# A change to a kernel

A Trainium2 kernel in raw Bass. Each change is traced through the code before it is run; then its result is given, and at the end why.

## The inputs

The reference program's inputs, by name, type and shape:

~~~text
x: float32 [32, 128, 1024]
ctx_4096: float32 [32, 128, 1024]
L0_xattn_Wq: float32 [128, 128]
L0_xattn_bq: float32 [128]
L0_xattn_Wk: float32 [128, 128]
L0_xattn_bk: float32 [128]
L0_xattn_Wv: float32 [128, 128]
L0_xattn_bv: float32 [128]
L0_xattn_Wo: float32 [128, 128]
L0_xattn_bo: float32 [128]
L0_xattn_gn_w: float32 [128]
L0_xattn_gn_b: float32 [128]
L1_xattn_Wq: float32 [1024, 1024]
L1_xattn_Aq: float32 [1024, 16]
L1_xattn_Bq: float32 [16, 1024]
L1_xattn_Wk: float32 [1024, 256]
L1_xattn_Ak: float32 [1024, 16]
L1_xattn_Bk: float32 [16, 256]
L1_xattn_Wv: float32 [1024, 256]
L1_xattn_Av: float32 [1024, 16]
L1_xattn_Bv: float32 [16, 256]
L1_xattn_Wo: float32 [1024, 1024]
L1_xattn_Ao: float32 [1024, 16]
L1_xattn_Bo: float32 [16, 1024]
~~~

## The kernel

This version passes the check below. Parts that the changes do not touch are left out, as marked.

~~~python
from contextlib import ExitStack
import concourse.bass as bass
from concourse import mybir
F32 = mybir.dt.float32
F32R = mybir.dt.float32r
BF16 = mybir.dt.bfloat16
ALU = mybir.AluOpType
ACT = mybir.ActivationFunctionType
AX_X = mybir.AxisListType.X
P = 128
BANK = 512
DMA = 16
def xattn_two_layers(nc, x, ctx_4096, Wq0, bq0, Wk0, bk0, Wv0, bv0, Wo0, bo0, gn_w, gn_b,
                     Wq, Aq, Bq, Wk, Ak, Bk, Wv, Av, Bv, Wo, Ao, Bo, out):
    B, E, L = x.shape
# ... lines 16 to 18 left out
    NC = HID // P
    HALF = HID // 2
    H0, D0 = 8, E // 8
    NH, HD = 32, HID // 32
    NKV = KV // HD
    GROUP = NH // NKV
    GQ = P // HD
    NQ = NKV // GQ
    HEADS = GQ * GROUP
    RING = 3
    HALVES = B * NQ
    GB = 4
    NG = B // GB
    PAIRS = B // 2
    PRODUCTS = 7
# ... lines 34 to 39 left out
    with ExitStack() as ctx:
# ... lines 41 to 55 left out
        q_dram = scratch("q_dram", (HALVES, P, 2, GROUP * P))
        lse_dram = scratch("lse_dram", (NG, P, 2, P))
        v_dram = scratch("v_dram", (B, P, KV))
        wo_dram = scratch("wo_dram", (4, P, GROUP, BANK))
# ... lines 60 to 93 left out
        columns = sb("columns", [P, 5])
        bq_col, bv_col, bo_col, gnw_col, gnb_col = (columns[:, i:i + 1] for i in range(5))
# ... lines 96 to 122 left out
        SCORE_ROWS, STACK_ROWS, LSE_ROWS = slice(0, 3 * HD), slice(0, 3 * HD + 2), slice(3 * HD, 3 * HD + 2)
        BOTH_ROWS, THIRD_ROWS = slice(0, 2 * HD), slice(2 * HD, 3 * HD)
        PIECE = 2 * GROUP * BANK * 4
# ... lines 126 to 130 left out
        q_stack = [sb(f"q_stack{i}", [3 * HD + 2, GQ, GROUP, P], F32R) for i in range(RING)]
# ... lines 132 to 135 left out
        op = {0: sb("op0", [P, 2, GROUP, P], F32R)}
        last_place = at[0]
        op[1] = sb("op1", [P, 2, GROUP, P], F32R)
        maxes = sb("maxes", [P, GB * GB * NQ, GQ, GROUP])
        sums = sb("sums", [P, GB * GB * NQ, GQ, GROUP])
# ... lines 141 to 150 left out
        def tile_at(name, place, dtype=F32):
            at[0] = place
            return sb(name, [P, GROUP, BANK], dtype)
        w_blk = [tile_at(f"w_blk{i}", block_place[i]) for i in range(4)]
        w_sum = {m: tile_at(f"w_sum{m}", place) for m, place in sum_place.items()}
# ... lines 156 to 158 left out
        wo = [[tile_at(f"wo{m}_{part}", place[m], F32R) for part, place in enumerate((hi_place, lo_place))]
              for m in range(PRODUCTS)]
        at[0] = hT_place + PIECE
        for m in range(2, 6):
            op[m] = sb(f"op{m}", [P, 2, GROUP, P], F32R)
# ... lines 164 to 166 left out
        h_blk = [sb(f"h_blk{i}", [P, BANK]) for i in range(2)]
        lse_rows = sb("lse_rows", [P, 1, 2, P])
        at[0] = q_place + 4 * 2 * GB * 2 * P
        op[6] = sb("op6", [P, 2, GROUP, P], F32R)
        h_blk += [sb(f"h_blk{i}", [P, BANK]) for i in (2, 3)]
# ... lines 172 to 177 left out
        S = {n: ctx.enter_context(nc.semaphore(n)) for n in (
# ... lines 179 to 186 left out
            "st1_mm", "dev", "nm", "st2", "st2_mm", "ve", "pow", "gsc", "gbi", "h", "kv_mm",
            "kv", "kv_keys", "kT_mm", "kT_hi", "kT", "h_out0", "h_out1", "kv_out0", "kv_out1", "stack_ones",
            "h_in0", "h_in1", "hT_mm", "hT_hi", "hT_lo", "q_mm", "q_hi", "q_lo", "q_out0", "q_out1",
            *(f"score_in{i}" for i in range(4)),
            "score_keys0", "score_keys1", *(f"again_in{i}" for i in range(4)), "rows_in0", "rows_in1", "v_in0", "v_in1", "sc_mm", "max", "neg", "exp",
            "ln", "lse", "lse_mm", "lse_hi", "lse_lo", "lse_out0", "lse_out1", "lse_out2", "lse_out3",
            "st_mm", "st_exp", "pv_mm", "c", "comb", "op_hi", "op_lo", "o_mm", "kept", "o",
            "wo_in0", "wo_in1", "wo_in2", "wo_in3", "wo_hi", "wo_lo", "wo_mix",
            "h_blk0", "h_blk1", "h_blk2", "h_blk3", "out0", "out1", "out2", "out3")}
        CONST = {n: i + 1 for i, n in enumerate((
            "zero_kv", "ident_zero", "mask_zero", "ident", "above", "mask", "ones", "avg", "zero_q", "zero_o"))}
        units = [("kv", c, 0) for c in range(NC)]
        units += [("q", c, half) for c in range(NC) for half in range(2)]
        units += [("o", *of) for c in range(GROUP) for of in ((c, 0), (c, 1), (c + GROUP, 1), (c + GROUP, 0))]
        N_UNITS = len(units)
        FIRST_Q, FIRST_O = NC, NC + 2 * NC
        def units_of(b):
            if b < 2:
                return ()
            if b < 5:
                return (FIRST_Q + b - 2,)
            if b < 7:
# ... lines 209 to 214 stand in the diff
            if n < FIRST_O:
                return DMA * ((n - FIRST_Q) // 2 + 1)
            return DMA * NC + DMA * GQ * ((n - FIRST_O) // 2 + 1)
        def raw_piece(n):
            return wkv_raw[:, units[n][1], :] if n < FIRST_Q else w_raw[raw_of(n)][:]
        def prep_parts(n):
            m, c, half = units[n]
            raw = raw_piece(n)
            if m == "kv":
                return raw, wkv_hi[:, c, :], wkv_lo[:, c, :]
            hi, lo = (wq[:, half * GROUP:(half + 1) * GROUP, part, c, :].rearrange(
                "p j (g d) -> p g j d", g=GQ) for part in range(2))
            return raw.rearrange("p (g j d) -> p g j d", g=GQ, j=GROUP), hi, lo
        def raw_out(n):
            return DMA * ((n - FIRST_O) // 2 + 1)
        factors = {"kv": ((Ak, 0, Bk, 0), (Av, R, Bv, KV)), "q": ((Aq, 0, Bq, 0),), "o": ((Ao, 0, Bo, 0),)}
        LORA_IN = {"kv": 8 * DMA, "q": 4 * DMA, "o": 11 * DMA}
        LORA_AT = {"kv": 0, "q": 2, "o": 4}
        small_uses = [(("lora", m, h), "lora_aT", LORA_AT[m] + h + 1) for m in ("kv",) for h in range(2)]
        small_uses += [(("prep", n), "prep_merged", n + 1) for n in range(NC)]
        for b in range(1, B):
# ... lines 236 to 238 left out
            small_uses += [(("prep", n), "prep_merged", n + 1) for n in units_of(b)[-1:]]
# ... lines 240 to 244 left out
        for b in range(B):
            for n in units_of(b)[:-1]:
# ... lines 247 to 253 left out
        END = QUERY_SLOTS + STEP * PAIRS
# ... lines 255 to 261 left out
        SCORE_UNITS = HALVES * GROUP
        score_slot, score_at, log_slot, log_steps = {}, {}, {}, set()
        rest = 0
        for w in range(FIRST_SCORES, END):
# ... lines 266 to 268 left out
            if chunk < len(LOG_GROUPS) and n >= GB * NQ * GROUP * (LOG_GROUPS[chunk][-1] + 1):
# ... lines 270 to 272 left out
                elif i == 0:
                    log_slot[chunk] = w + 7
                    log_steps.add(pair)
# ... lines 276 to 279 left out
            elif w < QUERY_SLOTS:
# ... lines 281 to 305 left out
        turn_freed = {}
        last_in = {}
        for i in range(2 * B):
            turn_freed[i] = last_in.get(turn_bank(i), -1) + 1
            last_in[turn_bank(i)] = i
        def score_half(n):
            group, of = divmod(n // GQ, GB * NQ)
            q, b = divmod(of, GB)
            return NQ * (GB * group + b) + q
        def score_bank(n):
            return bank(5 + n % 3 if score_slot[n] < LAST_EARLY else 6 + n % 2)
        EARLY_SCORES = sum(w < LAST_EARLY for w in score_slot.values())
        score_freed = {}
        last_in = {}
        for n in range(SCORE_UNITS):
            where = 5 + n % 3 if n < EARLY_SCORES else 6 + n % 2
            score_freed[n] = last_in.get(where, -1) + 1
            last_in[where] = n
        def again_bank(n):
            return bank(4 + n % 2)
        def out_bank(pair, m):
            if pair == PAIRS - 1 and m > 2:
# ... lines 328 to 333 stand in the diff
        last_in = {}
        for n in range(SCORE_UNITS):
            score_place[n] = n % 8 if score_slot[n - n % 2] < FIRST_STACK_LAST else n % GROUP
            place_freed[n] = last_in.get(score_place[n], -1) + 1
            last_in[score_place[n]] = n
        TWO_STACKS = sum(score_slot[n - n % 2] < FIRST_STACK_LAST for n in score_slot)
        def place_in(n):
            return 2 * DMA * (sum(score_place[e] == score_place[n] for e in range(0, n, 2)) + 1)
        def again_stack(k):
            return q_stack[2 - k % 2]
        def queries_out(k):
            b, q = divmod(k, NQ)
            return (NC * (b // GB) + GROUP * q + GROUP) // 2 - 1
        WO_LOADS = {QUERY_SLOTS + w: i for i, w in enumerate((-31, -28, -23, -18))}
        WO_UPPER = {}
        for m, halves in enumerate(((-24, -23), (-11, -10), (-7, -6), (-3, -2), (0, 1), (4, 5), (8, 9))):
            for half, w in enumerate(halves):
                WO_UPPER.setdefault(QUERY_SLOTS + w, []).append((m, half))
        WO_LOWER = {}
        for m, halves in enumerate(((-18, -17), (-8, -7), (-4, -3), (-2, -1), (6, 7), (8, 9), (10, 11))):
            for half, w in enumerate(halves):
                WO_LOWER.setdefault(QUERY_SLOTS + w, []).append((m, half))
# ... lines 356 to 365 left out
        for n in range(0, HALVES * GQ, 2):
            if n >= 2 * GQ:
                w = again_slot(n + 1 - 2 * GQ) + 1
            elif n >= GQ:
# ... lines 370 to 380 left out
        def log_columns(chunk):
            first = LOG_GROUPS[chunk][0] % GB * GB * NQ
            return slice(first, first + GB * NQ * len(LOG_GROUPS[chunk]))
        def hT_tile(i):
            b, half = divmod(i, 2)
            return [hT[(b // GB + 1) % 2][:, b % GB // 2, part, GROUP * half:GROUP * (half + 1), b % 2 * P:(b % 2 + 1) * P]
                    for part in range(2)]
        def turned(i):
            return bank(turn_bank(i)).rearrange("p (c n) -> p c n", c=GROUP)
# ... lines 390 to 393 left out
        def tensor_program(pe):
# ... lines 395 to 411 left out
            def stack_lora(m, half):
                pe.wait_ge(S[f"lora_stack_{m}"], 3)
                if m != "kv" and half == 1:
                    pe.wait_ge(S["lora_aT"], LORA_AT[m] + 1)
                ps = small_bank("lora", m, half)
                for c in range(4):
                    t = pe.transpose(ps[:, c * P:(c + 1) * P], lora_a3[m][:, 4 * half + c, :], ident[:])
                t.then_inc(S["lora_turn"], 1)
# ... lines 420 to 440 left out
            def gram_products(b):
# ... lines 442 to 444 left out
                if units_of(b - 1)[:-1]:
                    pe.wait_ge(S["prep_merged"], units_of(b - 1)[0] + 1)
                if b - 1 in STACKED:
                    pe.wait_ge(S["lora_aT"], LORA_AT[STACKED[b - 1]] + 2)
# ... lines 449 to 454 left out
            def kv_products(b, chunks):
                for c in chunks:
# ... lines 457 to 521 left out
            def turn_h(i):
# ... lines 523 to 525 left out
                elif i < 2:
                    pe.wait_ge(S["yT_lo"], 2 * B)
                elif turn_bank(i) == 3:
# ... lines 529 to 533 left out
                for c in range(GROUP):
                    m = pe.transpose(bank(turn_bank(i))[:, c * P:(c + 1) * P],
                                     h_in[b % 2][:, (GROUP * half + c) * P:(GROUP * half + c + 1) * P], ident[:])
                m.then_inc(S["hT_mm"], 1)
            def project_first(w):
# ... lines 539 to 545 left out
                for c in range(quarter % 2 * GROUP, quarter % 2 * GROUP + GROUP):
                    for part, of in ((0, 0), (1, 0), (0, 1)):
                        m = pe.matmul(bank(u)[:, 2 * both * P:2 * (both + 1) * P], wq[:, u, part, c, :], hT[1][:, both, of, c, :],
                                      start=c == 0 and part == 0 and of == 0, stop=c == NC - 1 and of == 1)
                if both and quarter % 2:
                    m.then_inc(S["q_mm"], 1)
            def project_q(w):
# ... lines 553 to 557 left out
                for c in (2 * quarter, 2 * quarter + 1):
                    for part, of in ((0, 0), (1, 0), (0, 1)):
                        m = pe.matmul(bank(u % 2).rearrange("p (a n) -> p a n", a=2), wq[:, block, part, c, :],
                                      hT[(group + 1) % 2][:, :, of, c, :],
                                      start=c == 0 and part == 0 and of == 0, stop=c == NC - 1 and of == 1)
                if quarter == 3:
                    m.then_inc(S["q_mm"], 1)
            def project_o(pair, m, part):
                done = READS * pair
                if part == 0:
                    pe.wait_ge(S["op_lo"], PRODUCTS * pair + m + 1)
                    if pair == 0:
                        pe.wait_ge(S["wo_lo"], 2 * (m + 1))
                    if m == 0:
                        if pair:
                            pe.wait_ge(S["o"], done - 4)
                        else:
                            pe.wait_ge(S["hT_lo"], 2 * B)
                    elif m == 1:
                        if pair:
                            pe.wait_ge(S["o"], done - 1)
                        else:
                            pe.wait_ge(S["q_lo"], NC * NG - 1)
                    elif m == 2:
                        if pair:
                            pe.wait_ge(S["o"], done)
                        else:
                            pe.wait_ge(S["q_lo"], NC * NG)
                    elif pair == PAIRS - 1:
                        if m < 5:
                            pe.wait_ge(S["st_exp"], HALVES * GQ)
                        else:
                            pe.wait_ge(S["exp"], GQ * SCORE_UNITS)
                    elif m == 3:
                        pe.wait_ge(S["o"], done + 2)
                    elif m < 6:
# ... lines 594 to 603 stand in the diff
                k, g = divmod(n, GQ)
                place = score_place[n]
                if n == 0:
                    pe.wait_ge(S["h"], B)
                    pe.wait_ge(S["kT"], B)
                    pe.wait_ge(S["ve"], B)
                if g == 0:
                    pe.wait_ge(S[f"score_keys{k % 2}"], 2 * DMA * (k // 2 + 1))
                if n % 2 == 0:
                    pe.wait_ge(S[f"score_in{place // 2}"], place_in(n))
                if score_freed[n]:
                    pe.wait_ge(S["exp"], GQ * score_freed[n])
                for j in range(GROUP):
                    m = pe.matmul(score_bank(n)[:, j * P:(j + 1) * P], q_stack[place // GQ][SCORE_ROWS, g, j, :],
                                  k_stack[SCORE_ROWS, k % 2, g, :], start=True, stop=True)
                m.then_inc(S["sc_mm"], 1)
            def turn_log(chunk):
                before = sum(len(groups) for groups in LOG_GROUPS[:chunk])
                columns = log_columns(chunk)
                pe.wait_ge(S["lse"], chunk + 1)
                if chunk >= 2:
                    pe.wait_ge(S["c"], sum(w <= log_slot[chunk] + LOG_TURN for w in context_at))
                elif chunk:
# ... lines 627 to 629 left out
                for i in range(len(LOG_GROUPS[chunk])):
                    first = columns.start + i * GB * NQ
# ... lines 632 to 666 left out
            for half in range(2):
                stack_lora("kv", half)
# ... lines 669 to 690 left out
            for b in range(1, B):
# ... lines 692 to 698 left out
                if b in STACKED:
                    stack_lora(STACKED[b], 0)
# ... lines 701 to 704 left out
                for n in units_of(b)[:-1]:
# ... lines 706 to 710 left out
                if b in STACKED:
                    stack_lora(STACKED[b], 1)
# ... lines 713 to 721 left out
                for n in units_of(b)[-1:]:
# ... lines 723 to 727 left out
            for w in range(END):
# ... lines 729 to 734 left out
                elif w < QUERY_SLOTS:
# ... lines 736 to 753 left out
        def scalar_program(act):
            def stack_lora(m, half):
                act.wait_ge(S["lora_turn"], LORA_AT[m] + half + 1)
                act.copy(lora_aT[m][:, half * BANK:(half + 1) * BANK], small["lora", m, half]).then_inc(S["lora_hi"], 1)
# ... lines 758 to 768 left out
            def prep_round(n):
                raw, hi, lo = prep_parts(n)
                if n == FIRST_Q:
                    act.wait_ge(S["lora_b_lo"], 2)
                    act.wait_ge(S["lora_aT"], LORA_AT["q"] + 2)
                    act.wait_ge(S["wkv_lo_pool"], NC // 2)
                    act.wait_ge(S["wkv_lo_dve"], NC // 2)
                act.wait_ge(S["prep_merged"], n + 1)
                act.copy(hi, raw).then_inc(S["prep_hi"], 1)
            def out_hi(m, half):
                of = slice(2 * half, 2 * half + 2)
# ... lines 780 to 785 left out
                act.copy(wo[m][0][:, of, :], wo_raw[m][:, of, :]).then_inc(S["wo_hi"], 1)
# ... lines 787 to 823 left out
            def evacuate_n1(b):
                if b:
                    act.wait_ge(S["mix_mm"], b)
                act.wait_ge(S["n1_mm"], b + 1)
                act.copy(n1[:], small["n1", b][:, 0:P]).then_inc(S["n1"], 1)
# ... lines 829 to 851 left out
            def exponents(n):
# ... lines 853 to 858 left out
                for j in range(GROUP):
# ... lines 860 to 862 left out
            def logarithms(chunk):
                part = sums[:, log_columns(chunk), :, :].rearrange("p h g j -> p (h g j)")
                act.wait_ge(S["exp"], GQ * GROUP * GB * NQ * (LOG_GROUPS[chunk][-1] + 1))
# ... lines 866 to 875 left out
            def evacuate_context(k):
                if k == 0:
                    act.wait_ge(S["hT_mm"], 2 * B)
                if k >= 4:
                    act.wait_ge(S["comb"], 4 * (k // 4 - 1) + (1, 4, 3, 2)[k % 4])
                    act.wait_ge(S["op_lo"], PRODUCTS * (k // 4 - 1) + (5, 6, 4, 7)[k % 4])
                    if k % 4 == 2:
                        act.wait_ge(S["o"], READS * (k // 4 - 1) + 3)
                act.wait_ge(S["pv_mm"], k + 1)
                act.copy(c_sb[:, k % 4, :], bank(3)).then_inc(S["c"], 1)
            def keep_product(pair):
                act.wait_ge(S["op_lo"], PRODUCTS * pair + 4)
                act.wait_ge(S["o_mm"], PRODUCTS * pair + 1)
                act.copy(c_sb[:, 2, :], out_bank(pair, 0)).then_inc(S["kept"], 1)
# ... lines 890 to 893 left out
            for half in range(2):
                stack_lora("kv", half)
# ... lines 896 to 899 left out
            prep_round(0)
            begin_gram(0)
            turn_layer0()
            prep_round(1)
            prep_round(2)
            split_x(0)
            softmax0(0)
            prep_round(3)
            evacuate_n1(0)
            prep_round(4)
            round_mix(0)
            round_yT(1, 0)
            prep_round(5)
            round_yT(1, 1)
            prep_round(6)
            prep_round(7)
            sum_y(1)
            evacuate_kv(0)
            for b in range(1, B):
                last = b == B - 1
                if b == 1:
                    begin_gram(b)
                    split_x(b)
                else:
                    split_x(b)
                    begin_gram(b)
                scale_bias(b)
                if b in STACKED:
                    stack_lora(STACKED[b], 0)
                if b - 1 in STACKED:
                    round_factor(STACKED[b - 1])
                if units_of(b - 1) and units_of(b - 1)[-1] < FIRST_O:
                    prep_round(units_of(b - 1)[-1])
                round_yT(b + 1, 0)
                softmax0(b)
                if last:
# ... lines 936 to 944 stand in the diff
                if last:
                    round_hT(2)
# ... lines 947 to 954 stand in the diff
            for w in range(END + 1):
                for n in again_at.get(w - 1, ()):
                    probabilities(n)
                if w - 1 in context_at:
                    evacuate_context(context_at[w - 1])
                pair, i = step_of(w)
                if 0 <= pair < PAIRS and i == 2:
                    keep_product(pair)
                if w - 1 in turn_at and turn_at[w - 1] < 8:
                    round_hT(turn_at[w - 1])
                if w == 4:
                    write_h(B - 1)
                for part in WO_UPPER.get(w, ()):
                    out_hi(*part)
                if w in log_at:
                    logarithms(log_at[w])
                if w in score_at:
                    exponents(score_at[w])
        def vector_program(dve):
            def stack_lora(m, half):
                ps = small["lora", m, half]
                dst = lora_aT[m][:, half * BANK:(half + 1) * BANK]
                dve.wait_ge(S["lora_hi"], LORA_AT[m] + half + 1)
                dve.tensor_tensor(dst[32:64, :], ps[32:64, :], f32(dst[32:64, :]), ALU.subtract).then_inc(S["lora_aT"], 1)
            def rest_factor(m, half):
                of = slice(half * BANK, (half + 1) * BANK)
                dve.wait_ge(S["lora_b_hi"], 2 + (m == "o"))
                dve.tensor_tensor(lora_b[m][64:96, of], lora_b3[m][64:96, of], f32(lora_b[m][64:96, of]),
                                  ALU.subtract).then_inc(S["lora_b_lo"], 1)
# ... lines 984 to 989 left out
            def prep_merge(n):
# ... lines 991 to 997 left out
                dve.scalar_tensor_tensor(raw, small["prep", n], LORA_SCALE, raw, ALU.mult, ALU.add).then_inc(S["prep_merged"], 1)
            def begin_gram(b):
# ... lines 1000 to 1002 left out
                dve.tensor_tensor(gram[:], bank(3)[:, 0:P], gram_mixed[:], ALU.add).then_inc(S["gram_h"], 1)
            def finish_gram(b):
                dve.wait_ge(S["gram_h"], b + 1)
                dve.wait_ge(S["gram_turn"], b + 1)
                dve.tensor_tensor(gram[:], small["gram", b][:, 0:P], gram[:], ALU.add).then_inc(S["gram"], 1)
            def evacuate_t1(b):
                dve.wait_ge(S["ysum"], b + 1)
                dve.wait_ge(S["t1_mm"], b + 1)
                dve.scalar_tensor_tensor(t1[:], bqk[:, 1, :], y_sum[:, b % 2:b % 2 + 1], small["t1", b][:, 0:P],
                                         ALU.mult, ALU.add).then_inc(S["t1"], 1)
            def partition_stats(b):
# ... lines 1014 to 1020 left out
                dve.tensor_scalar(st, mv[:, 0:1], xbias, None, ALU.add).then_inc(S["st"], 1)
            def deviation(b):
# ... lines 1023 to 1027 left out
                dve.tensor_scalar(st2, dev, dev, mv[:, 1:2], ALU.mult, ALU.add).then_inc(S["st2"], 1)
            def norm_factors(b):
# ... lines 1030 to 1032 left out
                dve.tensor_scalar(ve, small["st2", b][:, 0:1], EPS, None, ALU.add).then_inc(S["ve"], 1)
            def norm_scale(b):
# ... lines 1035 to 1038 left out
                dve.tensor_scalar(gbi, nm, gsc, gnb_col, ALU.mult, ALU.add).then_inc(S["gbi"], 1)
            def softmax0_begin(b):
# ... lines 1041 to 1045 left out
                dve.scalar_tensor_tensor(att[:], small["s", b][:, 0:P], SCORE0, score_bias[:],
                                         ALU.mult, ALU.add).then_inc(S["s_sb"], 1)
# ... lines 1048 to 1056 left out
            def add_mix(b):
                ps = small["mix", b]
                dve.wait_ge(S["mix_mm"], b + 1)
                dve.tensor_tensor(mix[:], ps[:, 0:P], ident[:], ALU.add).then_inc(S["mix"], 1)
                dve.tensor_tensor(xbias, ps[:, P:P + 1], bo_col, ALU.add).then_inc(S["xbias"], 1)
# ... lines 1062 to 1080 left out
            def split_q(u):
                pair, of = divmod(u, 2)
                hi, lo = (q_part[pair % 2][:, part, :, of, :] for part in range(2))
# ... lines 1084 to 1089 left out
                if pair >= 2 and of == 0:
# ... lines 1091 to 1095 left out
            def maxima(n):
# ... lines 1097 to 1103 left out
                dve.tensor_reduce(largest, score_bank(n).rearrange("p (j t) -> p j t", j=GROUP), AX_X,
# ... lines 1105 to 1109 left out
            def log_sums(chunk):
                part, top = (t[:, log_columns(chunk), :, :].rearrange("p h g j -> p (h g j)") for t in (sums, maxes))
                dve.wait_ge(S["max"], GROUP * GB * NQ * (LOG_GROUPS[chunk][-1] + 1))
                dve.wait_ge(S["ln"], chunk + 1)
                dve.scalar_tensor_tensor(top, part, 1.0 / SCORE1, top, ALU.mult, ALU.add).then_inc(S["lse"], 1)
            def log_split(chunk):
# ... lines 1116 to 1121 left out
                elif chunk:
# ... lines 1123 to 1127 left out
            def out_lo(m, half):
                of = slice(2 * half, 2 * half + 2)
# ... lines 1130 to 1132 left out
                dve.tensor_tensor(wo[m][1][:, of, :], wo_raw[m][:, of, :], f32(wo[m][0][:, of, :]),
                                  ALU.subtract).then_inc(S["wo_lo"], 1)
            def split_op(pair, m):
# ... lines 1136 to 1141 left out
                if pair:
                    dve.wait_ge(S["o_mm"], PRODUCTS * (pair - 1) + m + 1)
                elif m == 1:
                    dve.wait_ge(S["lse_out1"], DMA)
                elif m == 6:
                    dve.wait_ge(S["q_out1"], 2 * DMA * NC * NG // 4)
                elif m:
                    dve.wait_ge(S["q_mm"], NC * NG)
                dve.tensor_scalar(op_part(m, 0), tile, 1.0, None, ALU.mult).then_inc(S["op_hi"], 1)
                dve.wait_ge(S["op_hi"], PRODUCTS * pair + m + 1)
                dve.tensor_tensor(op_part(m, 1), tile, f32(op_part(m, 0)), ALU.subtract).then_inc(S["op_lo"], 1)
            def combine(pair, which):
                a11, a12, a21, a22 = (c_sb[:, i, :] for i in range(4))
                if which == 1:
                    dve.wait_ge(S["c"], 4 * pair + 4)
                    dve.wait_ge(S["op_lo"], PRODUCTS * pair + 1)
                    dve.tensor_tensor(a11, a11, a21, ALU.subtract).then_inc(S["comb"], 1)
                elif which == 2:
                    if pair == 0:
                        dve.wait_ge(S["q_out0"], 2 * DMA * NC * NG // 4)
                    else:
                        dve.wait_ge(S["o"], READS * (pair - 1) + 9)
                    dve.wait_ge(S["comb"], 4 * pair + 1)
                    dve.tensor_tensor(s2_sb[:], a22, a11, ALU.subtract).then_inc(S["comb"], 1)
                elif which == 3:
                    dve.wait_ge(S["comb"], 4 * pair + 2)
                    dve.tensor_tensor(a21, a21, a22, ALU.add).then_inc(S["comb"], 1)
                else:
                    dve.wait_ge(S["op_lo"], PRODUCTS * pair + 2)
                    dve.wait_ge(S["comb"], 4 * pair + 3)
                    dve.tensor_tensor(a12, a12, s2_sb[:], ALU.subtract).then_inc(S["comb"], 1)
            def add_out(pair, which):
                def to(block, *terms):
                    dve.tensor_tensor(block[:], *terms, ALU.add).then_inc(S["o"], 1)
                done, products = READS * pair, PRODUCTS * pair
                m1, m2, m3, m4, m5, m6 = (out_bank(pair, m) for m in range(1, PRODUCTS))
                dve.wait_ge(S["o_mm"], products + {1: 1, 2: 2, 3: 3, 4: 3, 5: 4, 6: 4, 7: 5, 8: 5, 9: 5, 10: 6, 11: 7}[which])
                if which == 1:
                    dve.wait_ge(S["h_blk0"], DMA * (pair + 1))
                    dve.wait_ge(S["kept"], pair + 1)
                    to(h_blk[0], c_sb[:, 2, :], h_blk[0][:])
                elif which == 2:
                    dve.wait_ge(S["o"], done + 1)
                    to(h_blk[0], m1, h_blk[0][:])
                elif which == 3:
                    dve.wait_ge(S["op_lo"], products + 3)
                    dve.wait_ge(S["comb"], 4 * (pair + 1))
                    to(s2_sb, m2, c_sb[:, 2, :])
                elif which == 4:
                    dve.wait_ge(S["h_blk1"], DMA * (pair + 1))
                    dve.wait_ge(S["o"], done + 3)
                    to(h_blk[1], s2_sb[:], h_blk[1][:])
                elif which == 5:
                    dve.wait_ge(S["h_blk2"], DMA * (pair + 1))
                    to(h_blk[2], m3, h_blk[2][:])
                elif which == 6:
                    dve.wait_ge(S["o"], done + 4)
                    to(h_blk[1], m3, h_blk[1][:])
                elif which == 7:
                    dve.wait_ge(S["o"], done + 4)
                    to(s2_sb, m4, s2_sb[:])
                elif which == 8:
                    dve.wait_ge(S["o"], done + 7)
                    to(h_blk[2], s2_sb[:], h_blk[2][:])
                elif which == 9:
                    dve.wait_ge(S["h_blk3"], DMA * (pair + 1))
                    dve.wait_ge(S["o"], done + 7)
                    to(h_blk[3], s2_sb[:], h_blk[3][:])
# ... lines 1210 to 1218 stand in the diff
                dve.tensor_scalar(lora_a3["kv"][:, :, 32 * q:32 * q + 2 * R], lora_a["kv"][:, :, 0:2 * R], 1.0, None,
                                  ALU.mult).then_inc(S["lora_stack_kv"], 1)
            dve.wait_ge(S["lora_b_hi"], 1)
            dve.tensor_tensor(lora_b["kv"][64:96, :], lora_b3["kv"][64:96, :], f32(lora_b["kv"][64:96, :]),
                              ALU.subtract).then_inc(S["lora_stack_kv"], 1)
            def prep_lower(n):
                raw, hi, lo = prep_parts(n)
                dve.wait_ge(S["prep_hi"], n + 1)
                dve.tensor_tensor(lo, raw, f32(hi), ALU.subtract).then_inc(S["wkv_lo_dve"], 1)
            rest_yT(0, 0)
            for half in range(2):
                stack_lora("kv", half)
            rest_yT(0, 1)
            prep_merge(0)
            dve.wait_ge(S["const"], CONST["mask"])
            dve.wait_ge(S["bias_in"], 3 * DMA)
            dve.tensor_scalar(bq_scaled[:], bq_col, SCORE0 * L, None, ALU.mult).then_inc(S["bq_scaled"], 1)
            dve.wait_ge(S["bqk"], 1)
            dve.wait_ge(S["bq_scaled"], 1)
            dve.scalar_tensor_tensor(score_bias[:], bqk[:, 1, :], bq_scaled[:], score_bias[:],
                                     ALU.mult, ALU.add).then_inc(S["score_bias"], 1)
            prep_merge(1)
# ... lines 1241 to 1253 left out
            rest_mix(0)
            prep_lower(3)
            rest_yT(1, 0)
            prep_merge(7)
            prep_lower(5)
            rest_yT(1, 1)
            prep_lower(7)
            for b in range(1, B):
                partition_stats(b - 1)
                begin_gram(b)
                finish_gram(b)
                deviation(b - 1)
                evacuate_t1(b)
                norm_factors(b - 1)
                if b in STACKED:
                    stack_lora(STACKED[b], 0)
                softmax0_begin(b)
                norm_scale(b - 1)
                rest_yT(b + 1, 0)
                softmax0_end(b)
                for n in units_of(b)[:-1]:
# ... lines 1275 to 1285 stand in the diff
                if last:
# ... lines 1287 to 1292 stand in the diff
                for n in units_of(b)[-1:]:
                    prep_merge(n)
                if last:
                    split_hT(3)
            rest_kT(B - 1)
            partition_stats(B - 1)
            for w in range(END + 1):
                if w in score_at:
                    maxima(score_at[w])
                if w - 1 in turn_at:
                    split_hT(turn_at[w - 1])
                if w == 2:
                    deviation(B - 1)
                if w == 3:
                    norm_factors(B - 1)
                if w == 4:
                    norm_scale(B - 1)
                if w == 6:
                    split_q(0)
                if w % 4 == 0 and 8 <= w <= QUERY_SLOTS:
                    split_q(w // 4 - 1)
                chunk = log_chunk(w, LOG_ADD)
# ... lines 1315 to 1324 left out
                if 0 <= pair < PAIRS:
# ... lines 1326 to 1343 left out
                if -1 <= pair < PAIRS - 1:
# ... lines 1345 to 1348 left out
        def gpsimd_program(pool):
# ... lines 1350 to 1373 left out
            def out_sum(made, a, b):
                for c in range(GROUP):
                    done = pool.tensor_tensor(made[:, c, :], a[:, c, :], b[:, c, :], ALU.subtract)
                done.then_inc(S["wo_mix"], 1)
# ... lines 1378 to 1390 left out
                pool.wait_ge(S["q_mm"], used + 4)
                pool.wait_ge(S["wo_mix"], 3)
                out_sum(w_sum[6], b21, w_sum[2])
            def power(b):
                pool.wait_ge(S["ve"], b + 1)
                pool.tensor_tensor(rstd, ve, minus_half[:], ALU.pow).then_inc(S["pow"], 1)
            def stack_lora(m):
                stack = S[f"lora_stack_{m}"]
                pool.wait_ge(S["const"], CONST[f"zero_{m}"])
                pool.wait_ge(S[f"lora_in_{m}"], LORA_IN[m])
                for q in range(3):
                    pool.tensor_scalar(lora_a3[m][:, :, 32 * q:32 * q + R], lora_a[m][:, :, 0:R], 1.0, None,
                                       ALU.mult).then_inc(stack, 1)
            def lower_x(b):
                pool.wait_ge(S["x_hi"], b + 1)
                pool.tensor_tensor(x_lo[:], x_in[b % 2][:], f32(x_hi[:]), ALU.subtract).then_inc(S["x_lo"], 1)
            prep_rest(0)
            prep_rest(2)
            pool.wait_ge(S["att"], 1)
            lower_x(0)
            prep_rest(4)
            prep_rest(6)
# ... lines 1413 to 1421 stand in the diff
                    prep_rest(n)
            power(B - 1)
            pool.wait_ge(S["prep_mm"], N_UNITS)
            pool.wait_ge(S["h"], B)
            pool.memset(k_stack[LSE_ROWS, :, :, :].bitcast(F32), -1.0).then_inc(S["stack_ones"], 1)
            pool.wait_ge(S["stack_ones"], 1)
            out_weights()
        def sync_program(sp):
            def load_lora_a(m):
                for a, first, b, col in factors[m]:
                    if m == "o":
                        rows = a.rearrange("(q g j d) r -> q g d j r", q=NQ, g=GQ, j=GROUP)
                        for q in range(NQ):
                            for g in range(GQ):
                                sp.dma_start(lora_a[m][g * HD:(g + 1) * HD, q * GROUP:(q + 1) * GROUP, first:first + R],
                                             rows[q, g]).then_inc(S["lora_in_o"], DMA)
                    else:
                        sp.dma_start(lora_a[m][:, :, first:first + R],
                                     a.rearrange("(c p) r -> p c r", p=P)).then_inc(S[f"lora_in_{m}"], DMA)
            def load_lora_b(m):
                sp.wait_ge(S["const"], CONST[f"zero_{m}"])
                for a, first, b, col in factors[m]:
# ... lines 1444 to 1460 left out
            def load_raw(n):
# ... lines 1462 to 1464 left out
                of = slice(half * BANK, (half + 1) * BANK)
# ... lines 1466 to 1468 left out
                elif n >= FIRST_O + 2:
                    sp.wait_ge(S[f"wo_out{i}"], raw_out(n - 2))
                if m == "q":
                    sp.dma_start(w_raw[i][:], Wq[c * P:(c + 1) * P, of]).then_inc(S[f"w_raw{i}"], DMA)
                else:
                    rows = Wo.rearrange("(q g j d) n -> q j g d n", q=NQ, g=GQ, j=GROUP)[c // GROUP, c % GROUP]
                    for g in range(GQ):
                        sp.dma_start(w_raw[i][g * HD:(g + 1) * HD, :], rows[g, :, of]).then_inc(S[f"w_raw{i}"], DMA)
            def finish_unit(n):
                m, c, half = units[n]
                if m == "o":
                    sp.wait_ge(S["prep_merged"], n + 1)
                    sp.dma_start(wo_dram[(n - FIRST_O) % 4, :, c % GROUP, :], w_raw[raw_of(n)][:]).then_inc(
                        S[f"wo_out{raw_of(n)}"], DMA)
                    load_raw(n + 1)
                elif n + 2 <= FIRST_O:
# ... lines 1485 to 1499 left out
            def put_q(pair):
                group, of = divmod(pair, NC // 2)
                q, j = divmod(2 * of, GROUP)
# ... lines 1503 to 1512 left out
            def load_keys(place, k, done):
                sp.dma_start(f32(k_stack[BOTH_ROWS, place, :, :]).rearrange("r g t -> r (g t)"),
                             k_dram[k, 0].unsqueeze(1).to_broadcast([HD, 2, GQ * P])).then_inc(done, DMA)
                sp.dma_start(f32(k_stack[THIRD_ROWS, place, :, :]).rearrange("r g t -> r (g t)"),
                             k_dram[k, 1]).then_inc(done, DMA)
# ... lines 1518 to 1525 left out
            def load_stack(stack, k, g, done):
                places = f32(stack[:, g:g + 2, :, :]).rearrange("r g j n -> r g (j n)")
                rows = q_dram[k, g * HD:(g + 2) * HD].rearrange("(g d) a n -> g d a n", g=2)
                sp.dma_start(places[BOTH_ROWS], rows.rearrange("g d a n -> (d a) g n")).then_inc(done, DMA)
                sp.dma_start(places[THIRD_ROWS], rows[:, :, 0, :].rearrange("g d n -> d g n")).then_inc(done, DMA)
# ... lines 1531 to 1541 left out
            def load_again(n):
# ... lines 1543 to 1545 left out
                elif n >= GQ:
# ... lines 1547 to 1550 left out
            def load_rows(k):
                group, of = divmod(k, GB * NQ)
# ... lines 1553 to 1557 left out
                sp.dma_start(f32(again_stack(k)[LSE_ROWS, :, :, :]).rearrange("a g j n -> a (g j) n"),
                             lse_dram[group, of * HEADS:(of + 1) * HEADS].rearrange("r a n -> a r n")).then_inc(
# ... lines 1560 to 1566 left out
            def put_log(chunk):
                groups = LOG_GROUPS[chunk]
                tile = lse_rows if chunk >= 2 else lse_first
                sp.wait_ge(S["lse_lo"], chunk + 1)
                sp.dma_start(lse_dram[groups[0]:groups[-1] + 1].rearrange("e p a n -> p e a n"),
                             tile[:, 0:len(groups), :, :]).then_inc(S[f"lse_out{chunk}"], DMA)
            def load_wo(i):
                for tile in range(2):
                    sp.wait_ge(S[f"wo_out{tile}"], raw_out(N_UNITS - 2 + tile))
                sp.wait_ge(S["q_mm"], NC * (NG - 1))
                sp.dma_start(w_blk[i][:], wo_dram[i]).then_inc(S[f"wo_in{i}"], DMA)
            def block_of(pair, i):
                return 2 * pair + i // 2, slice((0, 1, 1, 0)[i] * BANK, ((0, 1, 1, 0)[i] + 1) * BANK)
            def load_block(pair, i):
                if pair >= PAIRS:
                    return
                b, of = block_of(pair, i)
                if pair:
                    sp.wait_ge(S[f"out{i}"], DMA * pair)
                else:
                    sp.wait_ge(S[f"q_out{i // 2}"], 2 * DMA * NC * NG // 4)
                sp.dma_start(h_blk[i][:], h_dram[b][:, of]).then_inc(S[f"h_blk{i}"], DMA)
# ... lines 1589 to 1595 stand in the diff
            def load_wkv(i):
                chunks = slice(i * NC // 2, (i + 1) * NC // 2)
                sp.dma_start(wkv_raw[:, chunks, 0:KV],
                             Wk.rearrange("(c p) n -> p c n", p=P)[:, chunks, :]).then_inc(S[f"wkv_in{i}"], DMA)
                sp.dma_start(wkv_raw[:, chunks, KV:2 * KV],
                             Wv.rearrange("(c p) n -> p c n", p=P)[:, chunks, :]).then_inc(S[f"wkv_in{i}"], DMA)
            for row, src in ((0, bq0), (1, bk0)):
                sp.dma_start(bias_rows[:, row, :], src.rearrange("(a n) -> a n", a=1)).then_inc(S["bias_in"], DMA)
            sp.dma_start(bq_col, bq0.rearrange("(n a) -> n a", a=1)).then_inc(S["bias_in"], DMA)
            load_wkv(0)
            for i, src in enumerate((Wq0, Wk0, Wo0)):
                sp.dma_start(w0_raw[:, i, :], src).then_inc(S["w0_in"], DMA)
            load_wkv(1)
            load_x(0)
            sp.dma_start(wv0[:], Wv0).then_inc(S["cols_in"], DMA)
            for col, src in ((bv_col, bv0), (bo_col, bo0), (gnw_col, gn_w), (gnb_col, gn_b)):
                sp.dma_start(col, src.rearrange("(n a) -> n a", a=1)).then_inc(S["cols_in"], DMA)
            load_y(1)
            load_lora_a("q")
            load_lora_b("q")
            load_raw(FIRST_Q)
            load_raw(FIRST_Q + 1)
            load_lora_a("o")
            load_lora_b("o")
            for b in range(B):
# ... lines 1621 to 1626 left out
                if b and units_of(b - 1):
                    finish_unit(units_of(b - 1)[-1])
# ... lines 1629 to 1635 left out
                for n in units_of(b)[:-1]:
                    finish_unit(n)
            write_kv(B - 1)
            for w in range(END + 2):
# ... lines 1640 to 1666 left out
                    load_wo(WO_LOADS[w])
                if w == QUERY_SLOTS - 2:
                    load_block(0, 0)
                    load_block(0, 1)
                if w == QUERY_SLOTS + 3:
                    load_block(0, 2)
                    load_block(0, 3)
                if 0 <= pair < PAIRS:
                    if i == 5:
                        write_block(pair, 0)
                    if i == 10:
                        load_block(pair + 1, 0)
                    if i == 12:
                        write_block(pair, 2)
                    if i == 14:
                        write_block(pair, 1)
                    if i == 15:
                        load_block(pair + 1, 2)
                if 0 < pair <= PAIRS:
                    if i == 1:
                        write_block(pair - 1, 3)
                        load_block(pair, 1)
# ... lines 1689 to 1695 stand in the diff
                tensor_program(eng)
            @block.scalar
            def _(eng):
                scalar_program(eng)
            @block.vector
            def _(eng):
                vector_program(eng)
            @block.gpsimd
            def _(eng):
                gpsimd_program(eng)
            @block.sync
            def _(eng):
                sync_program(eng)
_INS = ["x", "ctx_4096",
        "L0_xattn_Wq", "L0_xattn_bq", "L0_xattn_Wk", "L0_xattn_bk", "L0_xattn_Wv", "L0_xattn_bv",
        "L0_xattn_Wo", "L0_xattn_bo", "L0_xattn_gn_w", "L0_xattn_gn_b",
        "L1_xattn_Wq", "L1_xattn_Aq", "L1_xattn_Bq", "L1_xattn_Wk", "L1_xattn_Ak", "L1_xattn_Bk",
        "L1_xattn_Wv", "L1_xattn_Av", "L1_xattn_Bv", "L1_xattn_Wo", "L1_xattn_Ao", "L1_xattn_Bo"]
def kernel(**inputs):
    import numpy as np
    import concourse.bacc as bacc
    from concourse.bass_utils import run_bass_kernel_spmd
# ... lines 1718 to 1728 left out
~~~

## The check

Each version is built for the chip and then run in the instruction-level simulator with its race detector on. The run must end, and the outputs must be finite and agree with the reference within bounds. A version can fail by a data race, a semaphore race, a deadlock, NaN or inf, wrong values, a read of memory that it has not written, or a refusal by the build. The simulator fills memory that was never written with NaN and refuses most reads of bytes that still belong to an earlier tile.

## Change 1, to the kernel above

~~~diff
--- before.py
+++ after.py
@@ -209,6 +209,7 @@
                 return (FIRST_Q + 2 * b - 7, FIRST_Q + 2 * b - 6)
             return (FIRST_Q + b,)
         STACKED = {1: "q", 3: "o"}
+        FACTOR_END = 8
         def raw_of(n):
             return (n - FIRST_Q) % 2
         def raw_in(n):
@@ -328,6 +329,7 @@
                 return bank(m + 1)
             return bank(2 if m in (0, 4) else (m in (2, 5)) ^ (pair % 2))
         READS = 11
+        LAST_PRODUCT = (PAIRS - 1, PRODUCTS - 1)
         BLOCK_DONE = (2, 10, 8, 11)
         FIRST_STACK_LAST = LAST_EARLY - 4
         score_place, place_freed = {}, {}
@@ -594,10 +596,19 @@
                         pe.wait_ge(S["o"], done + 3)
                     else:
                         pe.wait_ge(S["o"], done + 6)
-                for c in (2 * part, 2 * part + 1):
+                if (pair, m) == LAST_PRODUCT:
+                    chunks, columns = range(GROUP), slice(part * 2 * P, (part + 1) * 2 * P)
+                    place = out_bank(pair, (m, 3)[part])
+                    if part == 1:
+                        pe.wait_ge(S["o"], done + 6)
+                else:
+                    chunks, columns, place = (2 * part, 2 * part + 1), slice(0, 4 * P), out_bank(pair, m)
+                for c in chunks:
                     for of, w in ((0, 0), (0, 1), (1, 0)):
-                        mm = pe.matmul(out_bank(pair, m), op[m][:, of, c, :], wo[m][w][:, c, :],
+                        mm = pe.matmul(place[:, columns], op[m][:, of, c, :], wo[m][w][:, c, columns],
                                        start=c == 0 and of == 0 and w == 0, stop=c == GROUP - 1 and of == 1)
+                if part == 0 and (pair, m) == LAST_PRODUCT:
+                    mm.then_inc(S["o_mm"], 1)
                 if part == 1:
                     mm.then_inc(S["o_mm"], 1)
             def scores(n):
@@ -936,9 +947,11 @@
                     round_hT(0)
                 write_h(b - 1)
                 round_yT(b + 1, 1)
+                evacuate_n1(b)
                 if b in STACKED:
                     stack_lora(STACKED[b], 1)
-                evacuate_n1(b)
+                for n in units_of(b)[:-1]:
+                    prep_round(n)
                 if last:
                     round_hT(1)
                 round_mix(b)
@@ -947,8 +960,6 @@
                 evacuate_kv(b)
                 evacuate_kT(b - 1)
                 sum_y(b + 1)
-                for n in units_of(b)[:-1]:
-                    prep_round(n)
                 if last:
                     round_hT(3)
             evacuate_kT(B - 1)
@@ -1210,9 +1221,15 @@
                 elif which == 10:
                     dve.wait_ge(S["o"], done + 6)
                     to(h_blk[1], m5, h_blk[1][:])
+                elif pair < PAIRS - 1:
+                    dve.wait_ge(S["o"], done + 9)
+                    to(h_blk[3], m6, h_blk[3][:])
                 else:
                     dve.wait_ge(S["o"], done + 9)
-                    to(h_blk[3], m6, h_blk[3][:])
+                    for half in range(2):
+                        columns = slice(half * 2 * P, (half + 1) * 2 * P)
+                        dve.wait_ge(S["o_mm"], products + 7 + half)
+                        dve.tensor_tensor(h_blk[3][:, columns], (m6, m3)[half][:, columns], h_blk[3][:, columns], ALU.add).then_inc(S["o"], 1)
             dve.wait_ge(S["const"], CONST["zero_kv"])
             dve.wait_ge(S["lora_in_kv"], LORA_IN["kv"])
             for q in range(3):
@@ -1275,11 +1292,11 @@
                     prep_merge(n)
                 if b - 1 in STACKED:
                     rest_factor(STACKED[b - 1], 0)
+                if b == FACTOR_END:
+                    rest_factor("o", 1)
                 rest_yT(b + 1, 1)
-                if b in STACKED:
-                    stack_lora(STACKED[b], 1)
-                if b - 1 in STACKED:
-                    rest_factor(STACKED[b - 1], 1)
+                if b - 1 in STACKED and STACKED[b - 1] == "q":
+                    rest_factor("q", 1)
                 last = b == B - 1
                 if last:
                     split_hT(0)
@@ -1287,6 +1304,8 @@
                     split_hT(1)
                 add_mix(b)
                 rest_mix(b)
+                if b in STACKED:
+                    stack_lora(STACKED[b], 1)
                 if last:
                     split_hT(2)
                 rest_kT(b - 1)
@@ -1413,9 +1432,12 @@
             stack_lora("q")
             for b in range(1, B):
                 lower_x(b)
+                if units_of(b - 1)[:-1]:
+                    power(b - 1)
                 if units_of(b - 1) and units_of(b - 1)[-1] < FIRST_O:
                     prep_rest(units_of(b - 1)[-1])
-                power(b - 1)
+                if not units_of(b - 1)[:-1]:
+                    power(b - 1)
                 if b == 1:
                     stack_lora("o")
                 for n in units_of(b)[:-1]:
@@ -1589,7 +1611,12 @@
             def write_block(pair, i):
                 b, of = block_of(pair, i)
                 sp.wait_ge(S["o"], READS * pair + BLOCK_DONE[i])
-                sp.dma_start(out[b][:, of], h_blk[i][:]).then_inc(S[f"out{i}"], DMA)
+                if pair < PAIRS - 1 or i < 3:
+                    sp.dma_start(out[b][:, of], h_blk[i][:]).then_inc(S[f"out{i}"], DMA)
+                else:
+                    sp.dma_start(out[b][:, of][:, 0:2 * P], h_blk[i][:, 0:2 * P]).then_inc(S[f"out{i}"], DMA)
+                    sp.wait_ge(S["o"], READS * PAIRS + 1)
+                    sp.dma_start(out[b][:, of][:, 2 * P:4 * P], h_blk[i][:, 2 * P:4 * P]).then_inc(S[f"out{i}"], DMA)
             load_lora_a("kv")
             load_y(0)
             load_lora_b("kv")
@@ -1689,7 +1716,7 @@
                     if i == 6:
                         load_block(pair, 3)
             for i in range(4):
-                sp.wait_ge(S[f"out{i}"], DMA * PAIRS)
+                sp.wait_ge(S[f"out{i}"], DMA * (PAIRS + (i == 3)))
         with nc.Block() as block:
             @block.tensor
             def _(eng):
~~~

### Trace

1. The hunks, in order.
 - `FACTOR_END = 8`: a constant.
 - `LAST_PRODUCT = (PAIRS - 1, PRODUCTS - 1)`: a constant naming the last pair's m = 6.
 - `project_o`: for that product only, work is split by output columns instead of chunks. Part 0 goes to `out_bank(pair, 6)`, part 1 to `out_bank(pair, 3)`, with an `o` wait and one more `o_mm` increment.
 - Scalar loop: `evacuate_n1(b)` moves above `stack_lora(.., 1)`, and `prep_round` of `units_of(b)[:-1]` moves up to follow it.
 - `add_out` which 11: the last pair does two column halves, each incrementing `o`.
 - Vector loop: `rest_factor("o", 1)` moves from b = 4 to b = 8, and `stack_lora(STACKED[b], 1)` moves below `rest_mix(b)`.
 - Pool loop: `power(b - 1)` comes before `prep_rest` when `units_of(b - 1)[:-1]` is non-empty.
 - `write_block` and the final wait: the last block 3 leaves in two DMAs, and `out3` is awaited at `DMA * (PAIRS + 1)`.

2. Shapes in the split product. `PIECE` and the old chunks `(2 * part, 2 * part + 1)` fit GROUP = 4, with P = 128 and BANK = 512. Part 0 covers columns 0:256 and part 1 covers 256:512, each over c = 0..3. That gives 12 matmuls per half, [128 x 256] fp32, which is 1 KiB of one bank. Start is set at c = 0, of = 0, w = 0, and stop at c = 3, of = 1, which is the last tuple `(1, 0)`. Each half therefore opens and closes its own group. All three terms remain. `columns` and `place` are locals assigned in both branches. Shapes and flags are sound.

3. Does part 1's `start` destroy a group still needed? The last pair has `return bank(m + 1)` for m > 2, so part 0 is in bank 7 and part 1 in bank 4. The Trainium skill's PSUM page says that `first_mm` clears bits over the whole 2 KiB bank on the written quadrants. The halves are in different banks, so half 0's sums are untouched. Bank 4 held product 3, whose readers are which 5, `to(h_blk[2], m3, ...)`, and which 6, `to(h_blk[1], m3, ...)`. These are the fifth and sixth `o` increments. Part 1 has `pe.wait_ge(S["o"], done + 6)`, with done = 11*(PAIRS-1). Both reads are finished.

4. Could bank 4 or 7 still belong to attention work? `again_bank` uses 4 and 5; product 3 of the last pair already waited `st_exp` at `HALVES * GQ`, its maximum. Bank 7 serves scores, and m = 6 takes the `exp` wait at `GQ * SCORE_UNITS` in part 0. Neither wait was removed.

5. Does the new PE wait close a cycle? Which 5 and 6 need `o_mm` at products+4, plus `h_blk` loads and earlier `o` values. Part 0 of m = 6 comes after products 0..5 on the same queue, and nothing in those adds needs part 1. Which 11 comes after them. No cycle appears.

6. The `o_mm` count. Part 0 raises it to products+7, part 1 to products+8 = 7*PAIRS+1. Could the surplus satisfy a later wait early? `split_op` looks back with `PRODUCTS * (pair - 1) + m + 1`, at most 7*(PAIRS-1). `keep_product` needs products+1. Nothing follows the last pair, so no wait is shifted.

7. Which 11 on the last pair. The table wait is products+7, then products+7 and +8 in the loop. Half 0 reads `m6` columns 0:256 in bank 7; half 1 reads `m3`, bank 4, columns 256:512. Each instruction has one PSUM and one SBUF input, legal on VectorE. While DVE reads bank 7, PE writes bank 4: different banks. `dve.wait_ge(S["o"], done + 9)` orders both after which 9 wrote `h_blk[3]`. The halves touch disjoint columns, so they need no order between them.

8. The output. `o` reaches 11*PAIRS after half 0 and 11*PAIRS+1 after half 1. `write_block` first waits 11*(PAIRS-1)+11 = 11*PAIRS and sends columns 0:256, then waits `READS * PAIRS + 1` and sends 256:512. Two DMAs share `out3`, and the skill's DMA page warns that partial counts from two in flight can mix. The only wait after them is `DMA * (PAIRS + (i == 3))`, the full total, so no partial value is consumed. The earlier ones had already been awaited by `load_block` at `DMA * pair`. This closes.

9. Units for the moved rounds. `units_of` gives two units only at b = 5 (FIRST_Q+3, +4) and b = 6 (FIRST_Q+5, +6). Act order at b = 5 stays FIRST_Q+2 and then +3, so `prep_hi` still counts by n. The copy waits `prep_merged` at n+1, which DVE raises in `prep_merge(n)` after `softmax0_end(b)` and before `rest_yT(b + 1, 1)`. That DVE stretch precedes `add_mix(b)`, which does not need the later `round_mix`. DVE's `rest_yT(b + 1, 1)` follows Act's `round_yT(b + 1, 1)`, still ahead of the moved line. No visible cycle appears.

10. `stack_lora` half 1 on DVE is now after `add_mix(b)`, which waits `mix_mm`. Could PE need that PSUM bank back before making mix? PE half 1 waits `LORA_AT[m] + 1` by hand, and `small_uses` visibly lists only "kv" lora entries. The explicit reuse guard is in `gram_products`: `pe.wait_ge(S["lora_aT"], LORA_AT[STACKED[b - 1]] + 2)`, one batch later. At b = 2 this needs 4, raised by DVE at b = 1 after `rest_mix(1)`. DVE's `begin_gram(2)` also comes later. The position of the mix matmul and the bank map are left out. The printed guard keeps an overwrite by gram away.

11. Consumers of `lora_aT`: `prep_round(FIRST_Q)` waits `LORA_AT["q"] + 2` = 4 in Act's b = 3, well after. Increment order kv, q, o is unchanged. Act's n1 evacuation ahead of half 1 waits only `mix_mm` at b and `n1_mm`, neither of which visibly depends on `lora_hi`.

12. `rest_factor("o", 1)` at b = 8 raises `lora_b_lo` to 4. The first o unit is FIRST_O = 24, and `(FIRST_Q + b,)` with FIRST_Q = 8 puts it at b = 16. The only printed wait, 2, is met at b = 2 by the two q calls. The o factor's PE wait is left out. Eight batches separate the new writer from the first product.

13. Pool at b = 6 and 7: `power(b - 1)` waits `ve` at b, raised by DVE `norm_factors(b - 1)`, which precedes softmax and `prep_merge` in the batch. `prep_rest` follows and is not visibly a source for those statistics. For other b the old order is kept.

14. Forecast: no failing access is found. The riskiest new access is part 1 writing bank 4, closed by `pe.wait_ge(S["o"], done + 6)`. The residual risk is a cycle through the unseen PE order around the delayed `stack_lora`. A pass is expected.

Verdict before the run: it passes the check (chance of passing: 82 in 100).

### Result

The version passed the check. It also gave the right result on a Trainium2 chip.

## Why change 1 passed

A near version failed with a data race:

~~~text
PsumBankConflict: PSUM bank conflict (core 0): DVE READ(bank3) and the earlier PE WRITE(bank3) both use PSUM bank 7, partitions 0-31, and nothing orders them: the earlier instruction is PE instruction #6657 and engine DVE is only synchronized with PE instructions through #6645.
Prior Instruction I-9571 :  PE Matmult out=[dt.float32@bank3_set+768:[[1024, 128], [1, 256]]] in=[dt.float32r@wo6_0_146_set+1792:[[2048, 128], [1, 256]], dt.float32r@op6_156_set+896:[[1024, 128], [1, 128]]] start_tensor_calc=False stop_tensor_calc=True tile_size=(128, 128) tile_position=(0, 0)  update:S[o_mm]++1
[cut]
~~~

From that version to this one:

~~~diff
--- before.py
+++ after.py
@@ -599,9 +599,12 @@
                 if (pair, m) == LAST_PRODUCT:
                     chunks, columns = range(GROUP), slice(part * 2 * P, (part + 1) * 2 * P)
+                    place = out_bank(pair, (m, 3)[part])
+                    if part == 1:
+                        pe.wait_ge(S["o"], done + 6)
                 else:
-                    chunks, columns = (2 * part, 2 * part + 1), slice(0, 4 * P)
+                    chunks, columns, place = (2 * part, 2 * part + 1), slice(0, 4 * P), out_bank(pair, m)
                 for c in chunks:
                     for of, w in ((0, 0), (0, 1), (1, 0)):
-                        mm = pe.matmul(out_bank(pair, m)[:, columns], op[m][:, of, c, :], wo[m][w][:, c, columns],
+                        mm = pe.matmul(place[:, columns], op[m][:, of, c, :], wo[m][w][:, c, columns],
                                        start=c == 0 and of == 0 and w == 0, stop=c == GROUP - 1 and of == 1)
                 if part == 0 and (pair, m) == LAST_PRODUCT:
@@ -1227,5 +1230,5 @@
                         columns = slice(half * 2 * P, (half + 1) * 2 * P)
                         dve.wait_ge(S["o_mm"], products + 7 + half)
-                        dve.tensor_tensor(h_blk[3][:, columns], m6[:, columns], h_blk[3][:, columns], ALU.add).then_inc(S["o"], 1)
+                        dve.tensor_tensor(h_blk[3][:, columns], (m6, m3)[half][:, columns], h_blk[3][:, columns], ALU.add).then_inc(S["o"], 1)
             dve.wait_ge(S["const"], CONST["zero_kv"])
             dve.wait_ge(S["lora_in_kv"], LORA_IN["kv"])
~~~

The weakest place is the last product, whose two column halves overlap in time: VectorE adds half 0 while TensorE still computes half 1. `place = out_bank(pair, (m, 3)[part])` puts half 0 in bank 7 and half 1 in bank 4, and `(m6, m3)[half]` reads them from there. `pe.wait_ge(S["o"], done + 6)` holds half 1 until the adds that read product 3 from bank 4 are done.

The near version put both halves in `out_bank(pair, m)`. The message names a PE write at `bank3_set+768`, columns 256 to 511 of bank 7, with `stop_tensor_calc=True` and an `o_mm` update: the final matmul of half 1. VectorE is synchronized through #6645, and 6657 - 6645 = 12, one half of 4 chunks times 3 terms. Its wait at `products + 7` thus covers only half 0, so the unordered read is likely the half 0 add, which the message does not identify by instruction.

The deciding rule is in the message and the Trainium skill's PSUM page: two engines on one bank and quadrant collide even at disjoint columns. This version also ran right on the chip; no chip run of the near version is shown.

The trace in hindsight. The forecast was right. Step 7 decided it, "different banks", supported by step 3 on `done + 6`. The 12 matmuls per half in step 2 match the distance 6657 - 6645. Step 3's "fifth and sixth" place of the adds fits the printed waits and `BLOCK_DONE`, but the calls to `add_out` are left out, as is the product order used in step 5. Steps 10, 12 and 13 also rested on left-out lines: the bank map, the o factor's PE wait and the body of `prep_rest`. The passing run settles step 14's doubt about a cycle around the delayed `stack_lora`, as far as the simulator goes; the chip's right result adds its own evidence.

To carry over. When a matmul output is split by columns so that another engine can read one part early, check that the parts lie in different PSUM banks, and that the borrowed bank's earlier readers are awaited before the first matmul into it.
